# A change to a kernel

A Trainium2 kernel in raw Bass. Each change is traced through the code before it is run; then its result is given, and at the end why.

## The inputs

From the reference program:

~~~python
kernel_name = 'mk_adaln_d1_jaxref_r4_6be65d'
~~~

The reference program's inputs, by name, type and shape:

~~~text
L0_attn_x: float32 [2, 2048, 256]
L0_attn_Wq: float32 [256, 256]
L0_attn_Wk: float32 [256, 256]
L0_attn_Wv: float32 [256, 256]
L0_attn_Wo: float32 [256, 256]
L0_ffn_w1s: float32 [256, 1024]
L0_ffn_w2s: float32 [256, 1024]
L0_ffn_w3s: float32 [1024, 256]
L0_ffn_W1: float32 [8, 256, 1024]
L0_ffn_W2: float32 [8, 256, 1024]
L0_ffn_W3: float32 [8, 1024, 256]
L0_ffn_Wg: float32 [256, 8]
L0_c: float32 [2, 256]
L0_wmod: float32 [256, 1536]
~~~

## The kernel

This version passes the check below. Parts that the changes do not touch are left out, as marked.

~~~python
import concourse.bass as bass
from concourse import mybir
from contextlib import ExitStack
F32 = mybir.dt.float32
F32R = mybir.dt.float32r
BF16 = mybir.dt.bfloat16
F16 = mybir.dt.float16
I32 = mybir.dt.int32
U32 = mybir.dt.uint32
ALU = mybir.AluOpType
ACT = mybir.ActivationFunctionType
AX = mybir.AxisListType
ds = bass.ds
P = 128
B, S, D = 2, 2048, 256
T = B * S
KD = D // P
H, HD = 16, 16
F = 1024
KF = F // P
E = 8
CHUNKS = T // P
TILE = 256
SUB = TILE // P
STEPS = T // TILE
TILES_MAX = T // TILE + E
SORTED = (TILES_MAX + 1) * TILE
XROW = D + 2
EPS = 1e-5
MASKED = -1e30
RING = 3
LOADS = 9
# ... lines 33 to 39 stand in the diff
    def __call__(self, ins):
        ins.then_inc(self.sem, 1)
        self.n += 1
    def wait(self):
        self.eng.wait_ge(self.sem, self.passed + self.n)
    def step(self, ins):
        self(ins)
        self.wait()
class Tensors:
    def __init__(self, nc, stack):
        self.nc, self.stack = nc, stack
    def sb(self, name, shape, dtype=F32):
        return self.stack.enter_context(self.nc.sbuf_tensor(name, shape, dtype))
    def ps(self, name, shape):
# ... lines 54 to 72 stand in the diff
        cond = t.sb("cond", [P, KD, B])
        cond_e = t.sb("cond_e", [P, KD, B])
        cond_silu = t.sb("cond_silu", [P, KD, B])
        cond_wide, wmod = g.cond_wide, g.wmod
        wqkv = t.sb("wqkv", [P, KD, 3 * D])
        zeros = g.zeros
        number = t.sb("number", [P, CHUNKS], I32)
        col_ps = t.ps("col_ps", [P, 512])
        cond_in, wmod_in, wq_in = (t.sem(n) for n in ("cond_in", "wmod_in", "wq_in"))
        act_done, col_done = (t.sem(n) for n in ("s_act_done", "s_col_done"))
        silu_done, dve_own, pool_own, zeroed = (
            t.sem(n) for n in ("silu_done", "s_dve_own", "s_pool_own", "zeroed"))
        pad_out = g.pad_out
        with nc.Block() as block:
            @block.sync
            def _(sp):
# ... lines 89 to 102 left out
                sp.dma_start(dram["v"][0:P, :].rearrange("p (a b) -> p a b", a=2),
                             zeros[:, 0:2, 0:H * VROW // 4].rearrange("p a b -> p a b").bitcast(BF16)
                             ).then_inc(pad_out, 16)
                sp.wait_ge(cond_in, 16)
            @block.gpsimd
            def _(pool):
                order = OwnOrder(pool, pool_own)
                order.step(nc.gpsimd.memset(zeros[:], 0.0))
                order.step(nc.gpsimd.iota(number[:, 0:SUB], pattern=[[P, SUB]], base=T, channel_multiplier=1))
                order.step(nc.gpsimd.tensor_copy(zeros[:, :, D], number[:, 0:SUB]))
                pool.sem_inc(zeroed, 1)
                order.step(nc.gpsimd.iota(number[:], pattern=[[P, CHUNKS]], base=0, channel_multiplier=1))
                order(nc.gpsimd.tensor_copy(g.x[:, :, D], number[:]))
                for b in range(B):
                    order(nc.gpsimd.memset(g.x[:, b * CHUNKS // B:(b + 1) * CHUNKS // B, D + 1:XROW], float(b)))
                order(nc.gpsimd.memset(g.ident[:], 0.0))
# ... lines 119 to 124 stand in the diff
                    pattern=[[-1, P]], channel_multiplier=1))
                order(nc.gpsimd.tensor_copy(g.identb[:], g.ident[:]))
                for m in range(2):
                    for head in range(2):
                        prev = g.mask[:, m, head * 256:head * 256 + P]
                        own = g.mask[:, m, head * 256 + P:head * 256 + 2 * P]
                        if m == 0:
                            order(nc.gpsimd.memset(prev, MASKED))
                        else:
                            order(nc.gpsimd.affine_select(
                                out=prev, in_=prev, compare_op=ALU.is_gt, fill=MASKED, base=0,
                                pattern=[[1, P]], channel_multiplier=-1))
                        order(nc.gpsimd.affine_select(
                            out=own, in_=own, compare_op=ALU.is_ge, fill=MASKED, base=0,
                            pattern=[[-1, P]], channel_multiplier=1))
                order.wait()
# ... lines 141 to 149 left out
            def _(dve):
                order = OwnOrder(dve, dve_own)
                dve.wait_ge(act_done, 1)
                order.step(nc.vector.tensor_scalar(cond_e[:], cond_e[:], 1.0, None, ALU.add))
                order.step(nc.vector.reciprocal(cond_e[:], cond_e[:]))
                order.step(nc.vector.tensor_tensor(cond_silu[:], cond[:], cond_e[:], ALU.mult))
# ... lines 156 to 160 left out
                order(nc.vector.tensor_scalar(g.scale_a[:], cols[:, 1].rearrange("p m b -> p b m"),
                                              1.0, None, ALU.add))
                dve.wait_ge(act_done, 3)
                order(nc.vector.scalar_tensor_tensor(
                    g.wqkv_lo[:, :, 0:D], wqkv[:, :, 0:D], HD ** -0.5, g.wqkv_hi[:, :, 0:D].bitcast(F32),
                    ALU.mult, ALU.subtract))
                order(nc.vector.tensor_tensor(g.wqkv_lo[:, :, D:3 * D], wqkv[:, :, D:3 * D],
                                              g.wqkv_hi[:, :, D:3 * D].bitcast(F32), ALU.subtract))
                order.wait()
            @block.tensor
            def _(pe):
                pe.wait_ge(silu_done, 1)
                pe.wait_ge(wmod_in, 16)
                for n in range(2 * KD):
                    for k in range(KD):
                        last = nc.tensor.matmul(col_ps[:, n * B:(n + 1) * B], wmod[:, k, n * P:(n + 1) * P],
                                                cond_silu[:, k, :], start=(k == 0), stop=(k == KD - 1))
                last.then_inc(col_done, 1)
def load_tokens(sp, g, dram, m, u):
    sp.dma_start(g.x[:, ds(m * SUB, SUB), 0:D],
                 dram["x"][ds(m * TILE, TILE), :].rearrange("(s p) d -> p s d", p=P)).then_inc(g.x_in[u], 16)
def project(nc, g, dram):
    with ExitStack() as stack:
        t = Tensors(nc, stack)
        xn = t.sb("xn", [P, 2, SUB, D])
        h_t = t.sb("h_t", [P, 2, KD, TILE])
        h_hi = t.sb("h_hi", [P, 2, KD, TILE], F32R)
        h_lo = t.sb("h_lo", [P, 2, KD, TILE], F32R)
        qk, v_rows, qk_out, v_out = g.qk, g.v_rows, g.qk_out, g.v_out
# ... lines 190 to 205 stand in the diff
        def steps(eng, body):
            with eng.Fori(0, STEPS // 2 - 2) as k:
                for u in range(2):
                    body(2 * k + u, u, k, None)
            for k in range(STEPS // 2 - 2, STEPS // 2):
                for u in range(2):
                    body(2 * k + u, u, k, 2 * k + u)
        def inside(n, ahead):
            return n is None or n + ahead < STEPS
        with nc.Block() as block:
            @block.sync
            def _(sp):
                for m in range(2, 4):
                    sp.wait_ge(x_in[m % 2], 16)
                    load_tokens(sp, g, dram, m, m % 2)
                def body(n, u, k, last):
                    if inside(last, 4):
# ... lines 223 to 230 left out
                    if last == STEPS - 2:
                        sp.wait_ge(g.pad_out, 32)
                        sp.wait_ge(qk_out[0], 16 * 2)
                        sp.wait_ge(v_out[0], 16 * 2)
                        load_chunk(sp, g, dram, 0, 0)
                steps(sp, body)
                sp.wait_ge(g.wo_in, 32)
            @block.gpsimd
            def _(pool):
                pool.sem_inc(s["qk_split"], 2)
                pool.sem_inc(s["v_rest_ready"], 2)
                pool.sem_inc(s["v_split"], 2)
                for u in range(2):
                    pool.sem_inc(qk_out[u], 16)
                    pool.sem_inc(v_out[u], 16)
                for u in range(2):
# ... lines 247 to 254 stand in the diff
                for m in range(3):
                    per = find_rstd(m, m % 2, m * per)
                def body(n, u, k, last):
                    if inside(last, 3):
                        find_rstd(n + 3, 1 - u, (n + 3) * per)
                    pool.wait_ge(s["v_1"], n + 1)
                    for c in range(SUB):
                        last_ins = nc.gpsimd.tensor_tensor(
                            v_rows[:, u, c, :, 2 * HD:3 * HD], v_rest[:, c].rearrange("p (h d) -> p h d", h=H),
                            v_rows[:, u, c, :, HD:2 * HD], ALU.subtract)
                    last_ins.then_inc(s["v_split"], 1)
                steps(pool, body)
            @block.scalar
            def _(act):
                def evacuate_h(m, u, batch):
                    act.wait_ge(s["h_transposed"], m + 1)
                    for kd in range(KD):
# ... lines 272 to 274 left out
                        last_ins = nc.scalar.activation(h_hi[:, u, kd], h_ps[:, kd], ACT.Identity, bias=sh, scale=sc)
                    last_ins.then_inc(s["hi_ready"], 1)
# ... lines 277 to 284 left out
                def body(n, u, k, last):
                    if inside(last, 1):
# ... lines 287 to 289 left out
                    for half in range(2):
                        last_ins = nc.scalar.activation(
                            qk[:, u, 0, 2 * half:2 * half + 2].rearrange("p m t -> p (m t)"),
                            qk_ps[:, u, half], ACT.Copy)
                    last_ins.then_inc(s["qk_hi"], 1)
                    act.wait_ge(s["v_done"], n + 1)
                    act.wait_ge(v_out[u], 16 * (k + 1))
                    nc.scalar.activation(v_rows[:, u, :, :, 0:HD], v_ps[:, u].rearrange("p c (h d) -> p c h d", h=H),
                                         ACT.Copy).then_inc(s["v_0"], 1)
                steps(act, body)
            @block.vector
            def _(dve):
                def take_stats(m, u, k, passed):
                    order = OwnOrder(dve, s["dve_own"], passed)
                    dve.wait_ge(x_in[u], 16 * (k + 1))
                    apart(nc, g)
# ... lines 306 to 320 stand in the diff
                    for c in range(SUB):
                        last_ins = nc.vector.tensor_scalar(
                            xn[:, u, c], g.x[:, ds(m * SUB + c, 1), 0:D].rearrange("p a d -> p (a d)"),
                            mean_var[:, u, c, 0:1], rstd[:, u, c:c + 1], ALU.subtract, ALU.mult)
                    last_ins.then_inc(s["xn_ready"], 1)
                def rest_of_h(m, u):
                    dve.wait_ge(s["hi_ready"], m + 1)
                    nc.vector.tensor_tensor(h_lo[:, u], h_t[:, u], h_hi[:, u].bitcast(F32),
                                            ALU.subtract).then_inc(s["lo_ready"], 1)
                per = take_stats(0, 0, 0, 0)
                take_stats(1, 1, 0, per)
                normalise(0, 0)
                take_stats(2, 0, 1, 2 * per)
                normalise(1, 1)
                rest_of_h(0, 0)
                def body(n, u, k, last):
                    if inside(last, 1):
                        rest_of_h(n + 1, 1 - u)
                    if inside(last, 2):
                        dve.wait_ge(s["h_transposed"], n + 1)
                        normalise(n + 2, u)
                    if inside(last, 3):
                        take_stats(n + 3, 1 - u, k + 1 + u, (n + 3) * per)
                    dve.wait_ge(s["qk_hi"], n + 1)
                    for half in range(2):
                        last_ins = nc.vector.tensor_tensor(
                            qk[:, u, 1, 2 * half:2 * half + 2].rearrange("p m t -> p (m t)"), qk_ps[:, u, half],
                            qk[:, u, 0, 2 * half:2 * half + 2].rearrange("p m t -> p (m t)").bitcast(F32), ALU.subtract)
                    last_ins.then_inc(s["qk_split"], 1)
                    dve.wait_ge(s["v_0"], n + 1)
                    dve.wait_ge(s["v_split"], n + 2)
                    nc.vector.tensor_tensor(
                        v_rest[:].rearrange("p c (h d) -> p c h d", h=H),
                        v_ps[:, u].rearrange("p c (h d) -> p c h d", h=H), v_rows[:, u, :, :, 0:HD],
                        ALU.subtract).then_inc(s["v_rest_ready"], 1)
# ... lines 356 to 360 left out
            def _(pe):
                def transpose_h(m, u):
                    pe.wait_ge(s["xn_ready"], m + 1)
                    for kd in range(KD):
                        for c in range(SUB):
                            last_ins = nc.tensor.transpose(h_ps[:, kd, c * P:(c + 1) * P],
                                                           xn[:, u, c, kd * P:(kd + 1) * P], g.ident[:])
                    last_ins.then_inc(s["h_transposed"], 1)
                pe.wait_ge(g.wmod_rest_in, 16)
                for b in range(B):
                    for half in range(2):
                        for k in range(KD):
                            last_ins = nc.tensor.matmul(
# ... lines 374 to 376 left out
                    last_ins.then_inc(s["rows_done"], 1)
                transpose_h(0, 0)
                pe.wait_ge(s["rows_used"], B)
                def body(n, u, k, last):
                    pe.wait_ge(s["lo_ready"], n + 1)
                    if inside(last, 1):
# ... lines 383 to 389 left out
                    for c in range(SUB):
                        cols = slice(c * P, (c + 1) * P)
                        last_ins = products(nc, v_ps[:, u, c],
# ... lines 393 to 395 left out
                    last_ins.then_inc(s["v_done"], 1)
                steps(pe, body)
def products(nc, out, operands, done):
    n = len(operands)
    for i, (l_hi, l_lo, r_hi, r_lo) in enumerate(operands):
        nc.tensor.matmul(out, l_lo, r_hi, start=(i == 0), stop=False)
        nc.tensor.matmul(out, l_hi, r_lo, start=False, stop=False)
        last = nc.tensor.matmul(out, l_hi, r_hi, start=False, stop=(i == n - 1))
    if done is not None:
        last.then_inc(done, 1)
    return last
# ... lines 407 to 412 left out
        sp.dma_start(g.k_stack[rows, r].bitcast(F32), k).then_inc(g.qkv_in[r], 16)
    sp.dma_start(g.v_win[:, r], dram["v"][ds(c * P, 2 * P), :].rearrange("(w p) n -> p w n", p=P)
                 ).then_inc(g.qkv_in[r], 16)
def attend(nc, g, dram):
    with ExitStack() as stack:
        t = Tensors(nc, stack)
        q_stack, k_stack, v_win, qkv_in = g.q_stack, g.k_stack, g.v_win, g.qkv_in
        sign, size = (g.raw[:, i * B * D:(i + 1) * B * D].rearrange("p (b d) -> p b d", b=B) for i in range(2))
        neg_max = t.sb("neg_max", [P, RING, 2])
        probs = t.sb("probs", [P, 2, 2, 2 * P])
        pt_hi = t.sb("pt_hi", [P, 2, 4, P], F16)
        pt_lo = t.sb("pt_lo", [P, 2, 4, P], F16)
        inverse = t.sb("inverse_sums", [P, 2, PAIRS])
        att_raw = t.sb("att_raw", [P, 2, PAIRS, HD])
        att = t.sb("att", [P, 2, PAIRS, HD])
        att_t = t.sb("att_t", [P, KD, P])
# ... lines 429 to 437 stand in the diff
        h_mul = t.sb("h_mul", [P, D])
        h = t.sb("h2", [P, RING, D])
        h_t = t.sb("h2_t", [P, KD, P])
        s_ps = t.ps("s_ps", [P, RING, 512])
        pt_ps = t.ps("pt_ps", [P, 2, 512])
        o_ps = t.ps("o_ps", [P, 2, 512])
        rows_ps = t.ps("rows_ps", [P, 512])
# ... lines 445 to 453 stand in the diff
                body(c, c % RING, c // RING)
            with eng.Fori(0, (CHUNKS - 5) // RING) as k:
                for v in range(RING):
                    body(2 + v + RING * k, (2 + v) % RING, k + (2 + v) // RING)
            for c in range(CHUNKS - 3, CHUNKS + 2):
                body(c, c % RING, c // RING)
        def within(c, back=0, ahead=0):
            return not isinstance(c, int) or back <= c < CHUNKS + back - ahead
        def flat(a):
            return a.rearrange("p a d -> p (a d)")
        with nc.Block() as block:
            @block.sync
            def _(sp):
                for c in range(1, RING):
                    for u in range(2):
                        stores = 2 if c < RING - 1 else STEPS // 2 + 1
# ... lines 470 to 476 left out
                def body(c, r, turn):
                    if within(c, back=2):
# ... lines 479 to 481 left out
                    if within(c, ahead=RING):
                        sp.wait_ge(s["pv_done"], PAIRS * (c + 1) + 2)
                        load_chunk(sp, g, dram, c + RING, r)
                    if isinstance(c, int) and c < 2:
                        pad("h_sorted", D, c)
                    if isinstance(c, int) and CHUNKS - 3 <= c < CHUNKS - 1:
                        pad("x_sorted", XROW, c - (CHUNKS - 3))
                    if isinstance(c, int) and c == CHUNKS - 1:
                        load_weights(sp, g, dram["w1s"], dram["w2s"], dram["w3s"], g.shared_in)
                chunks(body, sp)
                for r in range(RING):
                    sp.wait_ge(h_out[r], 16 * ((CHUNKS - 1 - r) // RING + 2))
                sp.wait_ge(zero_out, 16 * 2 * SUB)
            @block.gpsimd
            def _(pool):
                for name, n in (("p_transposed", 2), ("pv_done", 2), ("o_used", 2), ("att_transposed", 1),
                                ("logits_used", 2)):
# ... lines 499 to 505 stand in the diff
                        order = OwnOrder(pool, s["pool_own"], OWN * (c - 2) + ROOT)
                        slot, its_turn = (r + 1) % RING, turn - (r < 2)
                        batch = (c - 2) // (CHUNKS // B)
                        pool.wait_ge(s["xn_ready"], c - 1)
                        order.step(nc.gpsimd.tensor_tensor(h_mul[:], xn[:], flat(g.scale_b[:, ds(batch, 1), :]),
                                                           ALU.mult))
                        pool.wait_ge(h_out[slot], 16 * (its_turn + 1))
                        nc.gpsimd.tensor_tensor(h[:, slot], h_mul[:], flat(g.shift_b[:, ds(batch, 1), :]),
                                                ALU.add).then_inc(s["h_ready"], 1)
                    if within(c, back=1):
                        x = flat(g.x[:, ds(c - 1, 1), 0:D])
# ... lines 517 to 524 stand in the diff
                def exps(n, p, r):
                    act.wait_ge(s["max_ready"], n + 1)
                    act.wait_ge(s["p_transposed"], n + 1)
                    for i in range(2):
                        ins = nc.scalar.activation(probs[:, p % 2, i], s_ps[:, r, i * 2 * P:(i + 1) * 2 * P],
                                                   ACT.Exp, bias=neg_max[:, r, i:i + 1])
                    ins.then_inc(s["exp_done"], 1)
                exps(0, 0, 0)
                def body(c, r, turn):
                    for p in range(PAIRS):
                        n = PAIRS * c + p
                        if within(c, ahead=(p == PAIRS - 1)):
                            exps(n + 1, p + 1, (PAIRS * r + p + 1) % RING)
                        if p == 3 and within(c, back=1):
                            act.wait_ge(s["att_transposed"], c + 1)
                            nc.scalar.activation(att_t[:].rearrange("p k t -> p (k t)"), rows_ps[:, 0:D],
                                                 ACT.Copy).then_inc(s["att_t_ready"], 1)
                        if p == 6 and within(c, back=2):
                            act.wait_ge(s["h_transposed"], c - 1)
                            nc.scalar.activation(h_t[:].rearrange("p k t -> p (k t)"), rows_ps[:, 0:D],
                                                 ACT.Copy).then_inc(s["h_t_ready"], 1)
                        if within(c):
                            act.wait_ge(s["p_transposed"], n + 3)
                            act.wait_ge(s["pv_done"], n + 1)
                            nc.scalar.activation(pt_hi[:, p % 2].rearrange("p a t -> p (a t)"), pt_ps[:, p % 2],
                                                 ACT.Copy).then_inc(s["hi_done"], 1)
                chunks(body, act)
            @block.vector
            def _(dve):
# ... lines 554 to 557 left out
                def sum_parts(c, half):
                    dve.wait_ge(s["pv_done"], PAIRS * c + 4 * half + 4 + 2)
                    o = o_ps[:, half, 0:PAIRS * VROW].rearrange("p (h c) -> p h c", h=PAIRS)
                    nc.vector.tensor_reduce(
                        att_raw[:, half], o[:, :, 0:3 * HD].rearrange("p h (a d) -> p h d a", a=3), AX.X, ALU.add)
                    nc.vector.reciprocal(inverse[:, half], o[:, :, 3 * HD]).then_inc(s["o_used"], 1)
                def divide(c, half):
                    dve.wait_ge(s["o_used"], 2 * c + half + 1 + 2)
                    if half == 0:
                        dve.wait_ge(s["att_transposed"], c + 1)
                    nc.vector.tensor_tensor(
                        att[:, half], att_raw[:, half], inverse[:, half].unsqueeze(2).broadcast_to([P, PAIRS, HD]),
                        ALU.mult).then_inc(s["att_ready"], 1)
                def gate(c):
                    dve.wait_ge(s["projected"], c)
                    nc.vector.tensor_tensor(gated[:], rows_ps[:, D:2 * D],
                                            flat(g.gate_a[:, ds((c - 1) // (CHUNKS // B), 1), :]),
                                            ALU.mult).then_inc(s["gated_ready"], 1)
                def statistics(c):
                    dve.wait_ge(s["x_ready"], c)
# ... lines 578 to 591 stand in the diff
                                            ALU.subtract, ALU.mult).then_inc(s["xn_ready"], 1)
                def keep_logits(c):
                    dve.wait_ge(s["logits_done"], c - 1)
                    nc.vector.tensor_copy(flat(g.logits[:, ds(c - 2, 1), :]), rows_ps[:, D:D + E]
                                          ).then_inc(s["logits_used"], 1)
                order = OwnOrder(dve, gates_own)
                for gate_rows in (g.gate_a, g.gate_b):
                    order.step(nc.vector.tensor_scalar(sign[:], gate_rows[:], 0.0, 2.0, ALU.is_ge, ALU.mult))
                    order.step(nc.vector.tensor_scalar(sign[:], sign[:], 1.0, None, ALU.subtract))
                    order.step(nc.vector.tensor_tensor(size[:], gate_rows[:], sign[:], ALU.mult))
                    order.step(nc.vector.tensor_scalar(size[:], size[:], 0.25, None, ALU.max))
                    order.step(nc.vector.tensor_tensor(gate_rows[:], size[:], sign[:], ALU.mult))
                order(nc.vector.tensor_tensor(g.gate_step[:], g.gate_b[:, 1, :], g.gate_b[:, 0, :], ALU.subtract))
                row_max(0, 0)
                row_max(1, 1)
                def body(c, r, turn):
                    for p in range(PAIRS):
# ... lines 609 to 614 stand in the diff
                            divide(c - 1, 1)
                        if p == 2 and within(c, back=2):
# ... lines 617 to 637 stand in the diff
                def which_mask(c):
                    per = CHUNKS // B
                    which = (c + per - 1) // per - c // per
                    return which if isinstance(which, int) else pe.snap(pe.to_reg(which), min_val=0, max_val=1)
                def scores(n, p, r, turn, mask, guard=True):
                    bank = (PAIRS * r + p) % RING
                    if p == 0:
                        pe.wait_ge(qkv_in[r], 16 * LOADS * (turn + 1))
                    if guard:
                        pe.wait_ge(s["exp_done"], n - 2)
                    nc.tensor.matmul(s_ps[:, bank], g.identb[:], flat(g.mask[:, ds(mask, 1), :]),
                                     start=True, stop=False)
                    for i in range(2):
                        ins = nc.tensor.matmul(s_ps[:, bank, i * 2 * P:(i + 1) * 2 * P], q_stack[:, r, 2 * p + i],
                                               k_stack[:, r, 2 * p + i], start=False, stop=(i == 1))
                    ins.then_inc(s["scored"], 1)
                def transpose_probs(n, p):
                    pe.wait_ge(s["exp_done"], n + 1)
                    for i in range(2):
                        for w in range(2):
                            ins = nc.tensor.transpose(pt_ps[:, p % 2, (2 * i + w) * P:(2 * i + w + 1) * P],
                                                      probs[:, p % 2, i, w * P:(w + 1) * P], g.ident[:])
                    ins.then_inc(s["p_transposed"], 1)
                def weigh(c, n, p, r):
                    pe.wait_ge(s["lo_done"], n + 1)
# ... lines 663 to 665 left out
                    for i in range(2):
                        head = 2 * p + i
                        col = (head % PAIRS) * VROW
                        for w in range(2):
                            for part, pt in enumerate((pt_lo, pt_hi)):
# ... lines 671 to 689 left out
                def body(c, r, turn):
                    mask = which_mask(c) if within(c) else None
                    for p in range(PAIRS):
                        n = PAIRS * c + p
                        q = p + RING
                        if p == 4 and within(c, back=1):
                            pe.wait_ge(s["att_t_ready"], c)
                            multiply_rows(att_t, g.wo, D, "projected")
                        if p == 7 and within(c, back=2):
                            pe.wait_ge(s["h_t_ready"], c - 1)
                            multiply_rows(h_t, g.wg, E, "logits_done")
                        if q < PAIRS:
                            if within(c):
                                scores(n + RING, q, r, turn, mask)
                        elif within(c, ahead=1):
# ... lines 705 to 707 left out
                        if within(c, ahead=(p == PAIRS - 1)):
                            transpose_probs(n + 1, p + 1)
                        if p == 2 and within(c, back=1):
                            pe.wait_ge(s["att_ready"], 2 * c)
                            pe.wait_ge(s["logits_used"], c)
                            transpose_rows(att[:].rearrange("p a h d -> p (a h d)"), "att_transposed")
                        if p == 5 and within(c, back=2):
                            pe.wait_ge(s["h_ready"], c - 1)
                            if within(c, back=1):
                                pe.wait_ge(s["gated_ready"], c)
                            transpose_rows(h[:, (r + 1) % RING], "h_transposed")
                        if within(c):
                            weigh(c, n, p, r)
                chunks(body, pe)
def route(nc, g, dram):
    with ExitStack() as stack:
# ... lines 724 to 730 left out
        whole = t.sb("whole", [P, E], I32)
# ... lines 732 to 736 left out
        hi_done, lo_done, eight_ready, chosen, ranked, own = (
            t.sem("r_" + n) for n in ("hi_done", "lo_done", "eight_ready", "chosen", "ranked", "own"))
        with nc.Block() as block:
# ... lines 740 to 743 left out
            def _(act):
                for i in range(3):
                    act.wait_ge(g.shared_in, 48)
                    cols = slice(i * KD * F, (i + 1) * KD * F)
                    nc.scalar.activation(g.w_hi[:, 0, cols], g.raw[:, cols], ACT.Copy).then_inc(hi_done, 1)
            @block.gpsimd
            def _(pool):
                for e in range(E):
                    nc.gpsimd.memset(less_eight[:, e:e + 1], float(e - E))
# ... lines 753 to 758 left out
                for i in range(1, 3):
                    pool.wait_ge(hi_done, i + 1)
                    cols = slice(i * KD * F, (i + 1) * KD * F)
                    nc.gpsimd.tensor_tensor(g.w_lo[:, 0, cols], g.raw[:, cols], g.w_hi[:, 0, cols].bitcast(F32),
                                            ALU.subtract).then_inc(lo_done, 1)
                pool.wait_ge(lo_done, 2)
            @block.vector
            def _(dve):
                order = OwnOrder(dve, own)
# ... lines 768 to 773 left out
                order.step(nc.vector.tensor_tensor(held[:], onehot[:], experts, ALU.mult))
# ... lines 775 to 777 left out
                dve.wait_ge(hi_done, 1)
                order(nc.vector.tensor_tensor(g.w_lo[:, 0, 0:KD * F], g.raw[:, 0:KD * F],
                                              g.w_hi[:, 0, 0:KD * F].bitcast(F32), ALU.subtract))
# ... lines 781 to 785 left out
                while d < CHUNKS:
                    order(nc.vector.tensor_tensor(sums[:, 1 - now, d:], sums[:, now, d:], sums[:, now, :CHUNKS - d],
                                                  ALU.add))
                    order.step(nc.vector.tensor_copy(sums[:, 1 - now, :d], sums[:, now, :d]))
                    now, d = 1 - now, 2 * d
                order.step(nc.vector.tensor_scalar(tiles[:], sums[:, now, CHUNKS - 1], float(TILE - 1), None, ALU.add))
                order.step(nc.vector.tensor_copy(whole[:], tiles[:]))
                order.step(nc.vector.tensor_scalar(whole[:], whole[:], TILE.bit_length() - 1, None,
                                                   ALU.logical_shift_right))
# ... lines 795 to 798 left out
                while d < E:
                    order(nc.vector.tensor_tensor(tile_sums[:, 1 - at, d:], tile_sums[:, at, d:],
                                                  tile_sums[:, at, :E - d], ALU.add))
                    order.step(nc.vector.tensor_copy(tile_sums[:, 1 - at, :d], tile_sums[:, at, :d]))
                    at, d = 1 - at, 2 * d
                order(nc.vector.memset(bounds[:, 0:1], float(STEPS)))
                order(nc.vector.tensor_scalar(bounds[:, 1:], tile_sums[:, at], float(STEPS), None, ALU.add))
                order.step(nc.vector.tensor_tensor(tiles[:], tile_sums[:, at], tiles[:], ALU.subtract))
                order(nc.vector.tensor_copy(g.bounds[:], bounds[:]))
                order(nc.vector.tensor_scalar(tiles[:], tiles[:], float(TILE), None, ALU.mult))
                order.step(nc.vector.tensor_tensor(sums[:, now], sums[:, now], counts[:], ALU.subtract))
                order.step(nc.vector.tensor_tensor(sums[:, now], sums[:, now],
                                                   rank_ps[:, 0:CHUNKS * E].rearrange("p (c e) -> p c e", e=E), ALU.add))
                order.step(nc.vector.tensor_tensor(sums[:, now], sums[:, now],
                                                   tiles[:].unsqueeze(1).broadcast_to(wide), ALU.add))
                order.step(nc.vector.tensor_tensor(sums[:, now], sums[:, now], onehot[:], ALU.mult))
                order.step(nc.vector.tensor_reduce(top[:], sums[:, now], AX.X, ALU.add))
# ... lines 816 to 833 left out
def experts(nc, g, dram):
    with ExitStack() as stack:
# ... lines 836 to 851 left out
        names = ("scattered", "index_h_ready", "index_x_ready", "h_transposed", "h_hi_ready", "h_ready", "gu_done", "gelu_done",
                 "mul_done", "a_hi_done", "a_ready", "y_done", "x_ready", "y_used", "x_rows_out", "x_rows_free", "x_in", "gates_ready", "raw_in",
# ... lines 854 to 856 left out
        def tiles(eng, body, before=None):
# ... lines 858 to 878 left out
        with nc.Block() as block:
            @block.sync
            def _(sp):
                def body(i, slot, nxt, routed, last):
                    snap = (lambda v: v) if isinstance(i, int) else (lambda v: sp.snap(sp.to_reg(v)))
                    scattered = snap(SUB * 16 * (i + 1))
                    at = snap((i + 1 - STEPS if routed or last else i + 1) * TILE)
                    x_at = snap((i - STEPS) * TILE)
                    sp.wait_ge(s["h_transposed"], i + 1)
                    if not routed:
                        sp.wait_ge(s["scattered"], scattered)
                    load_rows(sp, g, dram, "h_sorted" if routed or last else "h_rows", at)
# ... lines 891 to 901 left out
            def _(pool):
# ... lines 903 to 907 left out
                def apart_on_pool(cell):
                    return nc.gpsimd.tensor_tensor(g.scrap[:, cell:cell + 1], g.scrap[:, 1:2], g.scrap[:, 1:2], ALU.add)
# ... lines 910 to 924 left out
                def body(i, slot, nxt, routed, last):
                    if not routed and not last:
                        scatter_h(i + 1)
                    if nxt is not None:
                        for p in range(PIECES):
                            pool.wait_ge(s["hi_split"], PIECES * nxt + p + 1)
                            cols = slice(p * PIECE, (p + 1) * PIECE)
                            ins = nc.gpsimd.tensor_tensor(g.w_lo[:, 1 - slot, cols], g.raw[:, cols],
                                                          g.w_hi[:, 1 - slot, cols].bitcast(F32), ALU.subtract)
# ... lines 934 to 936 left out
                    pool.wait_ge(s["x_ready"], i + 1)
# ... lines 938 to 955 left out
            def _(act):
                def evacuate_h(i):
                    act.wait_ge(s["h_transposed"], i + 1)
                    nc.scalar.activation(h_hi[:], h_ps[:], ACT.Copy).then_inc(s["h_hi_ready"], 1)
                def body(i, slot, nxt, routed, last):
# ... lines 961 to 974 left out
            def _(dve):
                def rest_of_h(i):
                    dve.wait_ge(s["h_hi_ready"], i + 1)
                    nc.vector.tensor_tensor(h_lo[:], h_ps[:], h_hi[:].bitcast(F32), ALU.subtract).then_inc(s["h_ready"], 1)
                def body(i, slot, nxt, routed, last):
                    def low(j):
                        dve.wait_ge(s["a_hi_done"], KF * i + j + 1)
                        nc.vector.tensor_tensor(a_lo[:, j], a[:, j % 3], a_hi[:, j].bitcast(F32),
                                                ALU.subtract).then_inc(s["a_ready"], 1)
                    for j in range(KF):
                        dve.wait_ge(s["gelu_done"], KF * i + j + 1)
                        nc.vector.tensor_tensor(a[:, j % 3], gelu[:, j % 2], gu_ps[:, j % 4, TILE:2 * TILE],
                                                ALU.mult).then_inc(s["mul_done"], 1)
# ... lines 988 to 993 left out
                    if routed:
                        dve.wait_ge(s["x_in"], 16 * (i + 1))
                        for c in range(SUB):
                            ins = nc.vector.scalar_tensor_tensor(
                                gates[:, c], g.gate_step[:], x_rows[:, c, D + 1:XROW], g.gate_b[:, 0, :],
                                ALU.mult, ALU.add)
# ... lines 1000 to 1006 left out
                    for c in range(SUB):
                        ins = nc.vector.tensor_tensor(gated[:, c, 0:D], y_ps[:, c, 0:D], gate(c), ALU.mult)
# ... lines 1009 to 1013 left out
                    nc.vector.tensor_tensor(x_rows[:, :, 0:n], x[:, :, 0:n], gated[:, :, 0:n],
                                            ALU.add).then_inc(s["x_ready"], 1)
# ... lines 1016 to 1020 left out
            def _(pe):
                def transpose_h(i):
# ... lines 1023 to 1027 left out
                    ins.then_inc(s["h_transposed"], 1)
# ... lines 1029 to 1032 left out
                def body(i, slot, nxt, routed, last):
# ... lines 1034 to 1040 left out
                                     [(*weights(slot, which, kd, cols, F), h_hi[:, kd], h_lo[:, kd])
                                      for kd in range(KD)], s["gu_done"] if which else None)
                    transpose_h(i + 1)
                    pe.wait_ge(s["y_used"], i + 1)
                    for k in range(KF):
                        pe.wait_ge(s["a_ready"], KF * i + k + 1)
                        w_hi, w_lo = weights(slot, 2, k, slice(0, D), D)
                        for c in range(SUB):
                            cols = slice(c * P, (c + 1) * P)
                            out = y_ps[:, c, 0:D]
                            nc.tensor.matmul(out, a_lo[:, k, cols], w_hi, start=(k == 0), stop=False)
                            nc.tensor.matmul(out, a_hi[:, k, cols], w_lo, start=False, stop=False)
                            ins = nc.tensor.matmul(out, a_hi[:, k, cols], w_hi, start=False, stop=(k == KF - 1))
                    ins.then_inc(s["y_done"], 1)
                transpose_h(0)
                tiles(pe, body, lambda e: pe.wait_ge(s["lo_split"], e + 1))
class Globals:
# ... lines 1058 to 1064 stand in the diff
        self.gate_b = t.sb("gate_b", [P, B, D])
        self.raw = t.sb("w_raw", [P, 3 * KD * F])
        self.shared_in = t.sem("shared_in")
        self.gate_step = t.sb("gate_step", [P, D])
    def for_attention(self, t):
        self.identb = t.sb("identb", [P, P], BF16)
        self.mask = t.sb("mask", [P, 2, 512], BF16)
        self.zeros = t.sb("zeros", [P, SUB, XROW])
        self.wmod = self.raw[:, 0:KD * 6 * D].rearrange("p (k n) -> p k n", k=KD)
        self.cond_wide = self.raw[:, KD * 6 * D:KD * (6 * D + B * P)].rearrange("p (k b n) -> p k b n", k=KD, b=B)
        self.x_in = [t.sem(f"x_in{u}") for u in range(2)]
        self.wmod_rest_in, self.wo_in, self.pad_out = (t.sem(n) for n in ("wmod_rest_in", "wo_in", "pad_out"))
        self.qk = t.sb("qk_hilo", [P, 2, 2, 4, TILE], F32R)
        self.v_rows = t.sb("v_rows", [P, 2, SUB, H, VROW], BF16)
        self.qk_out = [t.sem(f"qk_out{u}") for u in range(2)]
        self.v_out = [t.sem(f"v_out{u}") for u in range(2)]
# ... lines 1081 to 1093 left out
    def for_experts(self, t):
        self.slots = t.sb("slots", [P, CHUNKS], U32)
        self.bounds = t.sb("bounds", [P, E + 1], I32)
# ... lines 1097 to 1100 left out
        self.before = t.sb("before", [P, P])
# ... lines 1102 to 1141 left out
~~~

## The check

Each version is built for the chip and then run in the instruction-level simulator with its race detector on. The run must end, and the outputs must be finite and agree with the reference within bounds. A version can fail by a data race, a semaphore race, a deadlock, NaN or inf, wrong values, a read of memory that it has not written, or a refusal by the build. The simulator fills memory that was never written with NaN and refuses most reads of bytes that still belong to an earlier tile.

## Change 1, to the kernel above

~~~diff
--- before.py
+++ after.py
@@ -33,7 +33,7 @@
 VROW = 50
 VCOLS = 3 * HD + 1
 PAIRS = H // 2
-RSQRT_MAGIC = 0x5F3759DF + 1
+RSQRT_MAGIC = float(0x5F3759DF)
 class OwnOrder:
     def __init__(self, eng, sem, passed=0):
         self.eng, self.sem, self.passed, self.n = eng, sem, passed, 0
@@ -54,19 +54,19 @@
         return self.stack.enter_context(self.nc.psum_tensor(name, shape, F32))
     def sem(self, name):
         return self.stack.enter_context(self.nc.semaphore(name))
-def rsqrt(nc, order, y, guess, v, t, g):
+def rsqrt(nc, order, y, variance, v, t, g):
     n = y.shape[-1]
-    order.step(nc.gpsimd.tensor_tensor(y.bitcast(I32), guess, g.magic[:, 0:n], ALU.add))
-    for i in range(3):
+    order.step(nc.gpsimd.tensor_tensor(v, variance, g.eps[:, 0:n], ALU.add))
+    order(nc.gpsimd.tensor_tensor(y, v, g.minus_half[:, 0:n], ALU.pow))
+    order.step(nc.gpsimd.tensor_tensor(v, v, g.minus_half[:, 0:n], ALU.mult))
+    for i in range(1):
         order.step(nc.gpsimd.tensor_tensor(t, y, y, ALU.mult))
         order.step(nc.gpsimd.tensor_tensor(t, t, v, ALU.mult))
         order.step(nc.gpsimd.tensor_tensor(t, t, g.three_halves[:, 0:n], ALU.add))
         last = nc.gpsimd.tensor_tensor(y, y, t, ALU.mult)
-        if i < 2:
-            order.step(last)
     return last
-def apart(nc, g):
-    nc.vector.tensor_copy(g.scrap[:, 0:1], g.scrap[:, 1:2])
+def apart(nc, g, cell=0):
+    nc.vector.tensor_copy(g.scrap[:, cell:cell + 1], g.scrap[:, 1:2])
 def setup(nc, g, dram):
     with ExitStack() as stack:
         t = Tensors(nc, stack)
@@ -119,6 +119,8 @@
                 order(nc.gpsimd.memset(g.mask[:], 0.0))
                 order(nc.gpsimd.memset(g.magic[:], RSQRT_MAGIC))
                 order(nc.gpsimd.memset(g.scrap[:], 0.0))
+                order(nc.gpsimd.memset(g.eps[:], EPS))
+                order(nc.gpsimd.memset(g.minus_half[:], -0.5))
                 order.step(nc.gpsimd.memset(g.three_halves[:], 1.5))
                 order.step(nc.gpsimd.affine_select(
                     out=g.ident[:], in_=g.ident[:], compare_op=ALU.not_equal, fill=1.0, base=0,
@@ -190,16 +192,14 @@
         v_rest = t.sb("v_rest", [P, SUB, D])
         stats = t.sb("stats", [P, 2, SUB, 6])
         mean_var = t.sb("mean_var", [P, 2, SUB, 2])
-        var = t.sb("var", [P, 2, SUB])
-        minus_half_var = t.sb("minus_half_var", [P, 2, SUB])
-        guess = t.sb("guess", [P, 2, SUB], I32)
+        newv = t.sb("newv", [P, 2, SUB])
         rstd = t.sb("rstd", [P, 2, SUB])
         newt = t.sb("newt", [P, 2, SUB])
         h_ps = t.ps("h_ps", [P, KD, TILE])
         qk_ps = t.ps("qk_ps", [P, 2, 2, 512])
         v_ps = t.ps("v_ps", [P, 2, SUB, D])
         x_in = g.x_in
-        names = ("guess_ready", "rstd_ready", "xn_ready", "h_transposed", "hi_ready", "lo_ready",
+        names = ("var_ready", "rstd_ready", "xn_ready", "h_transposed", "hi_ready", "lo_ready",
                  "qk_done", "v_done", "qk_hi", "qk_split", "v_0", "v_1", "v_rest_ready", "v_split", "rows_done", "rows_used", "dve_own",
                  "pool_own")
         s = {n: t.sem("p_" + n) for n in names}
@@ -247,8 +247,8 @@
                     nc.gpsimd.memset(v_rows[:, u, :, :, 3 * HD:VROW], 1.0)
                 def find_rstd(m, u, passed):
                     order = OwnOrder(pool, s["pool_own"], passed)
-                    pool.wait_ge(s["guess_ready"], m + 1)
-                    rsqrt(nc, order, rstd[:, u], guess[:, u], minus_half_var[:, u], newt[:, u],
+                    pool.wait_ge(s["var_ready"], m + 1)
+                    rsqrt(nc, order, rstd[:, u], mean_var[:, u, :, 1], newv[:, u], newt[:, u],
                           g).then_inc(s["rstd_ready"], 1)
                     return order.n
                 per = 0
@@ -306,15 +306,10 @@
                     for c in range(SUB):
                         order(nc.vector.bn_stats(stats[:, u, c], g.x[:, ds(m * SUB + c, 1), 0:D].rearrange("p a d -> p (a d)")))
                     order.wait()
-                    apart(nc, g)
+                    apart(nc, g, cell=2)
                     for c in range(SUB):
-                        order(nc.vector.bn_aggr(mean_var[:, u, c], stats[:, u, c]))
-                    order.wait()
-                    order(nc.vector.tensor_scalar(minus_half_var[:, u], mean_var[:, u, :, 1], EPS, -0.5,
-                                                  ALU.add, ALU.mult))
-                    order.step(nc.vector.tensor_scalar(var[:, u], mean_var[:, u, :, 1], EPS, None, ALU.add))
-                    nc.vector.tensor_scalar(guess[:, u], var[:, u].bitcast(I32), 1, -1, ALU.logical_shift_right,
-                                            ALU.bitwise_xor).then_inc(s["guess_ready"], 1)
+                        last_ins = nc.vector.bn_aggr(mean_var[:, u, c], stats[:, u, c])
+                    last_ins.then_inc(s["var_ready"], 1)
                     return order.n
                 def normalise(m, u):
                     dve.wait_ge(s["rstd_ready"], m + 1)
@@ -429,9 +424,7 @@
         gated = t.sb("gated", [P, D])
         stats = t.sb("stats2", [P, 6])
         mean_var = t.sb("mean_var2", [P, 2])
-        var = t.sb("var2", [P, 1])
-        minus_half_var = t.sb("minus_half_var2", [P, 1])
-        guess = t.sb("guess2", [P, 1], I32)
+        newv = t.sb("newv2", [P, 1])
         rstd = t.sb("rstd2", [P, 1])
         newt = t.sb("newt2", [P, 1])
         xn = t.sb("xn2", [P, D])
@@ -445,9 +438,9 @@
         h_out = [t.sem(f"h_out{r}") for r in range(RING)]
         zero_out, gates_own = t.sem("zero_out"), t.sem("gates_own")
         names = ("scored", "max_ready", "exp_done", "p_transposed", "hi_done", "lo_done", "pv_done", "o_used",
-                 "att_ready", "att_transposed", "att_t_ready", "projected", "gated_ready", "x_ready", "guess_ready",
+                 "att_ready", "att_transposed", "att_t_ready", "projected", "gated_ready", "x_ready", "var_ready",
                  "rstd_ready", "xn_ready", "h_ready", "h_transposed", "h_t_ready", "logits_done",
-                 "logits_used", "stats_ready", "dve_own", "pool_own")
+                 "logits_used", "stats_ready", "pool_own")
         s = {n: t.sem("a_" + n) for n in names}
         def chunks(body, eng):
             for c in range(2):
@@ -499,7 +492,7 @@
                     pool.sem_inc(s[name], n)
                 for r in range(RING):
                     pool.sem_inc(h_out[r], 16)
-                ROOT = 12
+                ROOT = 6
                 OWN = ROOT + 1
                 def body(c, r, turn):
                     if within(c, back=2):
@@ -517,8 +510,8 @@
                         pool.wait_ge(s["gated_ready"], c)
                         nc.gpsimd.tensor_tensor(x, x, gated[:], ALU.add).then_inc(s["x_ready"], 1)
                         order = OwnOrder(pool, s["pool_own"], OWN * (c - 1))
-                        pool.wait_ge(s["guess_ready"], c)
-                        rsqrt(nc, order, rstd[:], guess[:], minus_half_var[:], newt[:], g).then_inc(s["rstd_ready"], 1)
+                        pool.wait_ge(s["var_ready"], c)
+                        rsqrt(nc, order, rstd[:], mean_var[:, 1:2], newv[:], newt[:], g).then_inc(s["rstd_ready"], 1)
                 chunks(body, pool)
             @block.scalar
             def _(act):
@@ -578,14 +571,9 @@
                     apart(nc, g)
                     nc.vector.bn_stats(stats[:], flat(g.x[:, ds(c - 1, 1), 0:D])).then_inc(s["stats_ready"], 1)
                 def variance(c):
-                    order = OwnOrder(dve, s["dve_own"], 3 * (c - 1))
                     dve.wait_ge(s["stats_ready"], c)
-                    apart(nc, g)
-                    order.step(nc.vector.bn_aggr(mean_var[:], stats[:]))
-                    order(nc.vector.tensor_scalar(minus_half_var[:], mean_var[:, 1:2], EPS, -0.5, ALU.add, ALU.mult))
-                    order.step(nc.vector.tensor_scalar(var[:], mean_var[:, 1:2], EPS, None, ALU.add))
-                    nc.vector.tensor_scalar(guess[:], var[:].bitcast(I32), 1, -1, ALU.logical_shift_right,
-                                            ALU.bitwise_xor).then_inc(s["guess_ready"], 1)
+                    apart(nc, g, cell=2)
+                    nc.vector.bn_aggr(mean_var[:], stats[:]).then_inc(s["var_ready"], 1)
                 def normalise(c):
                     dve.wait_ge(s["rstd_ready"], c - 1)
                     nc.vector.tensor_scalar(xn[:], flat(g.x[:, ds(c - 2, 1), 0:D]), mean_var[:, 0:1], rstd[:, 0:1],
@@ -609,6 +597,11 @@
                         n = PAIRS * c + p
                         if within(c, ahead=(p >= PAIRS - 2)):
                             row_max(n + 2, (PAIRS * r + p + 2) % RING)
+                        if within(c):
+                            dve.wait_ge(s["hi_done"], n + 1)
+                            nc.vector.tensor_tensor(pt_lo[:, p % 2].rearrange("p a t -> p (a t)"), pt_ps[:, p % 2],
+                                                    pt_hi[:, p % 2].rearrange("p a t -> p (a t)"),
+                                                    ALU.subtract).then_inc(s["lo_done"], 1)
                         if p == 0 and within(c, back=1):
                             sum_parts(c - 1, 1)
                         if p == 1 and within(c, back=1):
@@ -617,21 +610,16 @@
                             normalise(c)
                         if p == 4 and within(c, back=1):
                             gate(c)
-                        if p == 5 and within(c):
+                        if p == 5 and within(c, back=1):
+                            statistics(c)
+                        if p == 6 and within(c):
                             sum_parts(c, 0)
-                        if p == 6 and within(c):
+                        if p == 6 and within(c, back=1):
+                            variance(c)
+                        if p == 7 and within(c):
                             divide(c, 0)
-                        if p == 6 and within(c, back=1):
-                            statistics(c)
-                        if p == 7 and within(c, back=1):
-                            variance(c)
                         if p == 7 and within(c, back=2):
                             keep_logits(c)
-                        if within(c):
-                            dve.wait_ge(s["hi_done"], n + 1)
-                            nc.vector.tensor_tensor(pt_lo[:, p % 2].rearrange("p a t -> p (a t)"), pt_ps[:, p % 2],
-                                                    pt_hi[:, p % 2].rearrange("p a t -> p (a t)"),
-                                                    ALU.subtract).then_inc(s["lo_done"], 1)
                 chunks(body, dve)
             @block.tensor
             def _(pe):
@@ -1058,7 +1046,9 @@
     def __init__(self, t):
         self.x = t.sb("x_res", [P, CHUNKS, XROW])
         self.ident = t.sb("ident", [P, P])
-        self.magic = t.sb("magic", [P, SUB], I32)
+        self.magic = t.sb("magic", [P, SUB])
+        self.eps = t.sb("eps", [P, SUB])
+        self.minus_half = t.sb("minus_half", [P, SUB])
         self.three_halves = t.sb("three_halves", [P, SUB])
         self.logits = t.sb("logits", [P, CHUNKS, E])
         self.scrap = t.sb("scrap", [P, 8])
~~~

### Trace

1. The hunks in diff order.
 - `RSQRT_MAGIC` becomes a float.
 - `rsqrt` gets `variance`, an eps add, a `pow`, and one Newton pass. `apart` takes `cell`.
 - Setup gains memsets of `g.eps` and `g.minus_half`.
 - `project`: `newv` replaces three buffers, and `var_ready` replaces `guess_ready`.
 - `find_rstd` reads `mean_var[:, u, :, 1]`.
 - `take_stats` ends at `bn_aggr`.
 - `attend`: `newv2`, names without `dve_own`, `ROOT = 6`, a new `rsqrt` call, a shorter `variance`.
 - The DVE body runs `pt_lo` earlier. `statistics`, `variance`, `sum_parts(c, 0)` and `divide(c, 0)` move.
 - Globals: `magic` is fp32; `eps` and `minus_half` are `[P, SUB]`.

2. Constants. Does each new name have a writer before its first read? `order(nc.gpsimd.memset(g.eps[:], EPS))` and the `-0.5` memset stand before `order.step(nc.gpsimd.memset(g.three_halves[:], 1.5))`, whose wait counts all earlier Pool increments. The readers are on Pool in later blocks. `magic` is now a float in an fp32 tile and `rsqrt` no longer reads it. `scrap` has 8 columns, so cell 2 is in range, and the source cell 1 was cleared. Space: the new tiles are a few bytes and several go away.

3. Arithmetic of `rsqrt`. v = var + eps; y = v^-0.5; v becomes -0.5·v; t = y²·v + 1.5; y = y·t. With y near v^-0.5, t = 1.5 - 0.5 = 1, so the pass is a correct Newton refinement. The variance is nonnegative, so v is at least about 1e-5 and no NaN arises.

4. Operands. All are SBUF fp32, so Pool touches no PSUM. In `project`, `mean_var[:, u, :, 1]` is [P, 2] with a step of 2, matching `g.eps[:, 0:2]`. In `attend`, [P, 1] meets `g.eps[:, 0:1]`. Whether Pool's tensor-tensor form accepts `ALU.pow` the Trainium skill does not say. It is a two-input elementwise op with a full-shape exponent tile, and no printed rule refuses it; this remains a residual risk.

5. Order inside `rsqrt`. The add is stepped, so `pow` reads a finished v. `pow` is counted but not waited for, and the next line overwrites v. Can the write pass the read? The Trainium skill (GPSIMD engine) warns that consecutive Pool instructions are no barrier between cores, but core k serves partitions 16k to 16k+15 of every instruction and starts N+1 after its share of N. Both instructions use identical partitions, so the core that reads v is the one that writes it. The step after the multiply waits for both increments, covering y before `t = y*y`. Each later RAW is stepped, and the last multiply reads a waited t and y.

6. Counts. Per call: add 1, pow 2, mult 3, three Newton steps to 6; the last instruction goes to `rstd_ready`. In `project`, `order.n` is 6: m = 0, 1, 2 start at 0, 6, 12, and the body at n = 0 starts at 18. The last find, m = STEPS - 1 = 15, starts at 90. In `attend`, `ROOT = 6` and `OWN = 7`: c = 1 starts at 0 and ends at 6. At c = 2 the `h_mul` step starts at 7·0 + 6 and reaches 7, then `rsqrt` starts at 7·1. At c = 33 only the h part runs, at 7·31 + 6 = 223, after c = 32 went from 217 to 223. All agree.

7. `take_stats`. Two `bn_stats` are counted, then waited, so `per` is 2: starts 0, 2, 4, then (n + 3)·2. The two `bn_aggr` write disjoint rows and only the last increments `var_ready`. DVE is a strict FIFO, so the first is not left behind the last; Pool then reads both after `var_ready >= m + 1`. `normalise` waits on `rstd_ready`, which follows `var_ready`, so its read of the mean is ordered too.

8. Reuse of `mean_var[:, u]`. Pool now reads it directly. Could `take_stats(m + 2)` overwrite it too early? At start, `normalise(0, 0)` waits for `rstd_ready` 1 before `take_stats(2, 0, ...)`. In the body, take_stats(n + 3) overwrites the half of n + 1, whose `normalise` ran one trip earlier. rstd is safe likewise: `var_ready` for m + 2 comes after `normalise(m)` in DVE order. `newv[:, u]` is used by Pool alone.

9. `attend` statistics. `statistics(c)` at p = 5 increments `stats_ready` to c; `variance(c)` at p = 6 waits for c. `mean_var2` of c - 1 is last read by `normalise(c)` at p = 2, earlier on DVE, and by Pool before `rstd_ready`. At c = 1 there is no `normalise`; at c = 32 `back=1` still holds, so 32 variances feed 32 `normalise` calls, the last at c = 33. The removed `dve_own` has its only printed use in the replaced lines.

10. Does the early `pt_lo` deadlock? lo(n) needs `hi_done` n + 1. ACT reaches it after exps(n + 1), which needs row_max(n + 1), one DVE step back, and at p = 3 after `att_transposed`, at p = 6 after `h_transposed`.
 - `att_transposed` at PE p = 2 needs `att_ready` 2c, that is divide(c - 1, 1) at DVE p = 1, which follows lo(1) only.
 - lo(1) needs transpose(1), issued at PE p = 0 before weigh(0).
 - `h_transposed` at PE p = 5 needs `h_ready` and `gated_ready`: DVE p = 2 and p = 4, both before lo(6).
 No item that lo(n) needs stands behind it in the same DVE step.

11. `statistics(c)` at p = 5 now blocks DVE earlier, on `x_ready` c. Pool needs `xn_ready` c - 1 (DVE p = 2), `h_out`, and `gated_ready` c (p = 4). `projected` is issued at PE p = 4 before weigh(4), from `att_t_ready` at ACT p = 3. Nothing here waits for DVE p = 5 or later. The wait on `h_out` rests on stores of earlier chunks, which do not need this DVE step.

12. `sum_parts(c, 0)` at p = 6 waits `pv_done` 8c + 6, weighs 0 to 3 with the head start of 2. These need lo(0..3), already issued. `divide(c, 0)` at p = 7 waits `o_used` 2c + 3, reached by that sum, and `att_transposed` c + 1, given at p = 2. `sum_parts(c - 1, 1)` at p = 0 now follows lo(8c); weigh(8c - 1) needs only lo(8c - 1). The order of `o_used` increments stays half 0, half 1. Weigh's own wait on `o_used` lies in lines 663 to 665, which are left out; no verdict rests on them beyond the unchanged order.

13. PSUM banks. lo(n) reads `pt_ps[:, p % 2]` after ACT's read by `hi_done`; transpose(n + 2) follows weigh(n), which waits `lo_done` n + 1. `pt_lo[:, p % 2]` is free because `hi_done` n + 1 follows `pv_done` n + 1, meaning weigh(n - 2) ended. For `rows_ps`, `gate` and `keep_logits` keep their waits and relative places.

14. Weighing: the counts, liveness and reuse all close. The riskiest new access is the in-place `v` multiply behind an unwaited `pow`, for which step 5 gives only the same-core order on equal partitions. Also open is the acceptance of `pow` on Pool. The forecast is that the version passes.

Verdict before the run: it passes the check (chance of passing: 80 in 100).

### Result

The version passed the check.

## Why change 1 passed

A near version failed with a data race:

~~~text
RaceCondition: Single-core race (core 0)
WRITE(scrap) without proper synchronization with prior op WRITE(scrap) which is DVE instruction #12, but this WRITE is only synchronized with DVE instructions through #11.
Prior Instruction I-579 : DVE TensorCopy wait:S[p_dve_own]>=2 out=[dt.float32@scrap_set:[[8, 128], [1, 1]]] in=[dt.float32@scrap_set+1:[[8, 128], [1, 1]]] 
Current Instruction I-583 : DVE TensorCopy wait:S[x_in1]>=16 out=[dt.float32@scrap_set:[[8, 128], [1, 1]]] in=[dt.float32@scrap_set+1:[[8, 128], [1, 1]]] 
~~~

From that version to this one:

~~~diff
--- before.py
+++ after.py
@@ -66,6 +66,6 @@
         last = nc.gpsimd.tensor_tensor(y, y, t, ALU.mult)
     return last
-def apart(nc, g):
-    nc.vector.tensor_copy(g.scrap[:, 0:1], g.scrap[:, 1:2])
+def apart(nc, g, cell=0):
+    nc.vector.tensor_copy(g.scrap[:, cell:cell + 1], g.scrap[:, 1:2])
 def setup(nc, g, dram):
     with ExitStack() as stack:
@@ -307,5 +307,5 @@
                         order(nc.vector.bn_stats(stats[:, u, c], g.x[:, ds(m * SUB + c, 1), 0:D].rearrange("p a d -> p (a d)")))
                     order.wait()
-                    apart(nc, g)
+                    apart(nc, g, cell=2)
                     for c in range(SUB):
                         last_ins = nc.vector.bn_aggr(mean_var[:, u, c], stats[:, u, c])
@@ -573,5 +573,5 @@
                 def variance(c):
                     dve.wait_ge(s["stats_ready"], c)
-                    apart(nc, g)
+                    apart(nc, g, cell=2)
                     nc.vector.bn_aggr(mean_var[:], stats[:]).then_inc(s["var_ready"], 1)
                 def normalise(c):
~~~

The easiest break was `apart` in `take_stats`. The earlier kernel followed the second `apart` with `bn_aggr`, `order.wait()` and an `order.step`, so that scratch write was known complete before the next tile. The change deletes those waits: `last_ins.then_inc(s["var_ready"], 1)` is not waited for by DVE.

In the near version both calls write `g.scrap[:, 0:1]`. The message names the pair: I-579, waiting `S[p_dve_own]>=2`, is the second `apart` of m = 0; I-583, waiting `S[x_in1]>=16`, is the first `apart` of m = 1. The latter is synchronized only through DVE #11, while the prior write is #12.

`apart(nc, g, cell=2)` separates them. Two writes of cell 0, and likewise two of cell 2, now have a `bn_stats` between them on DVE whose increment is waited for before the later or the next `apart`: cell 0 by `order.wait()` at 2, cell 2 by the wait at 4. In `attend`, `dve.wait_ge(s["stats_ready"], c)` does the same.

The deciding rule, from the message: on DVE, same-engine order does not by itself order two writes. The Trainium skill likewise says that DVE's DRAIN makes no read-after-write safe; it does not measure this write pair.

On a chip. No chip run of this version is shown, and a pass in the simulator leaves that open.

The trace in hindsight. No step decided it: step 2 saw only that "cell 2 is in range", and did not ask why the cell moved or what the deleted waits had covered. Step 7 counted the two waited `bn_stats` but not the `apart` write after them.

Step 10 is false at "follows lo(1) only": `divide(c - 1, 1)` also follows lo(0), `row_max` and `sum_parts(c - 1, 1)`; its no-deadlock finding holds. The other counts recompute.

The pass settles for the build and simulator step 4's doubt about `ALU.pow` on Pool. Step 11's claim on `h_out` rests on stores in left-out lines, and step 12 names its left-out lines.

To carry over. When a change removes same-engine waits, list every scratch write those waits also covered, and check that the next write of the same cell still follows a waited completion issued after it.
